# Reordering of the pipelined attention/routing step on the Pool, Activation, Vector and Tensor engines, with routing logits moved one step later

A Trainium2 kernel in raw Bass, reviewed for correctness before it was run.

## The reference

~~~python
import numpy as np
import jax
import jax.numpy as jnp
def _softmax(x, axis=-1):
    return jax.nn.softmax(x, axis=axis)
def _gelu(x):
    return jax.nn.gelu(x, approximate=True)
def _silu(x):
    return jax.nn.silu(x)
def _sigmoid(x):
    return jax.nn.sigmoid(x)
def _layernorm(x, axis=-1, eps=1e-05):
    m = jnp.mean(x, axis=axis, keepdims=True)
    v = jnp.var(x, axis=axis, keepdims=True)
    return (x - m) / jnp.sqrt(v + eps)
def _scatter_add(tgt, idx, src, axis=0):
    return tgt.at[idx].add(src)
def _segment_sum(src, seg, n):
    return jax.ops.segment_sum(src, seg, n)
kernel_name = 'mk_lm_tower_d1_tok_ids768_r4_343781'
def setup_inputs(seed: int=0):
    np.random.seed(seed)
    _w = jnp.asarray
    def _rec_inputs():
        import jax
        import jax.numpy as jnp
        _rk = jax.random.key(seed)
        x = jax.random.randint(jax.random.fold_in(_rk, 1), (8, 1024), 0, 12564, jnp.int32)
        return x
    x = _rec_inputs()
    def _L0_tok_setup():
        import jax, jax.numpy as jnp
        import numpy as np
        VOCAB = 50257
        DIM = 192
        B, S = (8, 512)
        key = jax.random.key(seed)
        k1, k2 = jax.random.split(key)
        x = jax.random.randint(k1, (B, S), 0, VOCAB, dtype=jnp.int64 if jax.config.jax_enable_x64 else jnp.int32)
        weight = jax.random.normal(k2, (VOCAB, DIM), dtype=jnp.float32)
        return {'x': x, 'weight': weight}
    _L0_tok_all = _L0_tok_setup()
    _L0_tok_in = {k: v for k, v in _L0_tok_all.items() if k in ('weight',)}
    del _L0_tok_all
    def _L0_attn_setup():
        import jax, jax.numpy as jnp
        import numpy as np
        EMBED_DIM = 192
        SEQ_LEN = 256
        BATCH = 32
        ALPHA = 0.99
        def _decay_mask(sl: int, alpha: float) -> jnp.ndarray:
            i = jnp.arange(sl, dtype=jnp.float32)
            diff = i[:, None] - i[None, :]
            return jnp.where(diff >= 0, jnp.float32(alpha) ** diff, 0.0)
        key = jax.random.key(seed)
        k1, k2 = jax.random.split(key)
        x = jax.random.normal(k1, (BATCH, SEQ_LEN, EMBED_DIM), dtype=jnp.float32)
        W_qkv = jax.random.normal(k2, (EMBED_DIM, 3 * EMBED_DIM), dtype=jnp.float32) * EMBED_DIM ** (-0.5)
        b_qkv = jnp.zeros((3 * EMBED_DIM,), dtype=jnp.float32)
        return {'x': x, 'W_qkv': W_qkv, 'b_qkv': b_qkv}
    _L0_attn_all = _L0_attn_setup()
    _L0_attn_in = {k: v for k, v in _L0_attn_all.items() if k in ('W_qkv', 'b_qkv')}
    del _L0_attn_all
    def _L0_ffn_setup():
        import jax, jax.numpy as jnp
        import numpy as np
        DIM = 192
        NUM_EXPERTS = 8
        TOP_K = 2
        MLP_RATIO = 4
        CAPACITY_RATIO = 1.25
        key = jax.random.key(seed)
        ks = jax.random.split(key, 6)
        B, N, C = (16, 256, DIM)
        H = MLP_RATIO * C
        s_in = 1.0 / np.sqrt(C)
        s_h = 1.0 / np.sqrt(H)
        return {'x': jax.random.normal(ks[0], (B, N, C), dtype=jnp.float32), 'Wg': jax.random.normal(ks[1], (C, NUM_EXPERTS), dtype=jnp.float32) * s_in, 'W1': jax.random.normal(ks[2], (NUM_EXPERTS, C, H), dtype=jnp.float32) * s_in, 'b1': jnp.zeros((NUM_EXPERTS, H), dtype=jnp.float32), 'W2': jax.random.normal(ks[3], (NUM_EXPERTS, H, C), dtype=jnp.float32) * s_h, 'b2': jnp.zeros((NUM_EXPERTS, C), dtype=jnp.float32)}
    _L0_ffn_all = _L0_ffn_setup()
    _L0_ffn_in = {k: v for k, v in _L0_ffn_all.items() if k in ('Wg', 'W1', 'b1', 'W2', 'b2')}
    del _L0_ffn_all
    return {'x': x, 'L0_tok_weight': _L0_tok_in['weight'], 'L0_attn_W_qkv': _L0_attn_in['W_qkv'], 'L0_attn_b_qkv': _L0_attn_in['b_qkv'], 'L0_ffn_Wg': _L0_ffn_in['Wg'], 'L0_ffn_W1': _L0_ffn_in['W1'], 'L0_ffn_b1': _L0_ffn_in['b1'], 'L0_ffn_W2': _L0_ffn_in['W2'], 'L0_ffn_b2': _L0_ffn_in['b2']}
def reference(x, L0_tok_weight, L0_attn_W_qkv, L0_attn_b_qkv, L0_ffn_Wg, L0_ffn_W1, L0_ffn_b1, L0_ffn_W2, L0_ffn_b2):
    import jax
    import jax.numpy as jnp
    def _L0_tok_ref(x, weight):
        import jax, jax.numpy as jnp
        import numpy as np
        VOCAB = 50257
        DIM = 192
        B, S = (8, 512)
        return weight[x]
    def _L0_attn_ref(x, W_qkv, b_qkv):
        import jax, jax.numpy as jnp
        import numpy as np
        EMBED_DIM = 192
        SEQ_LEN = 256
        BATCH = 32
        ALPHA = 0.99
        def _decay_mask(sl: int, alpha: float) -> jnp.ndarray:
            i = jnp.arange(sl, dtype=jnp.float32)
            diff = i[:, None] - i[None, :]
            return jnp.where(diff >= 0, jnp.float32(alpha) ** diff, 0.0)
        bs, sl, d = x.shape
        qkv = x @ W_qkv + b_qkv
        q, k, v = jnp.split(qkv, 3, axis=-1)
        M = _decay_mask(sl, ALPHA)
        dim_sqrt = jnp.sqrt(jnp.float32(d))
        scores = jnp.einsum('bsd,btd->bst', q, k) / dim_sqrt * M
        return jnp.einsum('bst,btd->bsd', scores, v)
    def _L0_ffn_ref(x, Wg, W1, b1, W2, b2):
        import jax, jax.numpy as jnp
        import numpy as np
        DIM = 192
        NUM_EXPERTS = 8
        TOP_K = 2
        MLP_RATIO = 4
        CAPACITY_RATIO = 1.25
        B, N, C = x.shape
        E = W1.shape[0]
        K = TOP_K
        T = B * N
        cap = int(CAPACITY_RATIO * T * K / E)
        xf = x.reshape(T, C)
        logits = xf @ Wg
        topv, topi = jax.lax.top_k(logits, K)
        w = jax.nn.softmax(topv, axis=-1)
        priority = w[:, 0]
        order = jnp.argsort(-priority)
        e_ids = topi[order].reshape(T * K)
        w_ord = w[order].reshape(T * K)
        tok_rep = jnp.repeat(order, K)
        oh = jax.nn.one_hot(e_ids, E, dtype=jnp.int32)
        pos = (jnp.cumsum(oh, axis=0) * oh).sum(-1) - 1
        keep = pos < cap
        slot = jnp.where(keep, e_ids * cap + pos, E * cap)
        buf = jnp.zeros((E * cap + 1, C), xf.dtype).at[slot].set(xf[tok_rep])
        buf_e = buf[:E * cap].reshape(E, cap, C)
        h = jax.nn.gelu(jnp.einsum('ecd,edh->ech', buf_e, W1) + b1[:, None, :], approximate=False)
        out = jnp.einsum('ech,ehd->ecd', h, W2) + b2[:, None, :]
        out_flat = jnp.concatenate([out.reshape(E * cap, C), jnp.zeros((1, C), xf.dtype)], axis=0)
        y_assign = out_flat[slot] * (w_ord * keep.astype(xf.dtype))[:, None]
        y = jnp.zeros((T, C), xf.dtype).at[tok_rep].add(y_assign)
        return y.reshape(B, N, C)
    h = _L0_tok_ref(x, L0_tok_weight)
    h = h + _L0_attn_ref(_layernorm(h, axis=-1), L0_attn_W_qkv, L0_attn_b_qkv)
    h = h + _L0_ffn_ref(_layernorm(h, axis=-1), L0_ffn_Wg, L0_ffn_W1, L0_ffn_b1, L0_ffn_W2, L0_ffn_b2)
    return h
_drawn_inputs = setup_inputs
def setup_inputs(seed=0):
    import zlib
    import numpy as np
    out = dict(_drawn_inputs(seed))
    spreads = {'L0_attn_b_qkv': (0.0, 0.1), 'L0_ffn_b1': (0.0, 0.8), 'L0_ffn_b2': (0.0, 0.8)}
    factors = {}
    for name, (base, spread) in spreads.items():
        noise = np.random.default_rng([zlib.crc32(name.encode()), seed]).standard_normal(out[name].shape)
        drawn = base * np.exp(spread * noise) if base else spread * noise
        out[name] = jnp.asarray(drawn.astype(out[name].dtype))
    for name, factor in factors.items():
        out[name] = (out[name] * factor).astype(out[name].dtype)
    return out
~~~

## The kernel before

This version passed the check below.

Parts that the change does not touch are left out, as marked.

~~~python
from contextlib import ExitStack
import numpy as np
import concourse.bass as bass
from concourse import mybir
ALU = mybir.AluOpType
ACT = mybir.ActivationFunctionType
F32 = mybir.dt.float32
F16 = mybir.dt.float16
I32 = mybir.dt.int32
U32 = mybir.dt.uint32
AX = mybir.AxisListType
P = 128
ALPHA = 0.99
LN_EPS = 1e-5
WSCALE = 64.0
CH = 4
GT = CH * P
TM = 256
META = 8
NCONST = 688
C_ID, C_UP, C_MASK, C_ONE, C_EX, C_REG, C_TOK, C_TAB, C_PAD = 0, 128, 256, 384, 512, 520, 528, 592, 672
C_ROW, C_VAR, C_OUT, C_POW = 674, 675, 676, 678
# ... lines 23 to 41 left out
def lm_tower(nc, x, emb, w_qkv, b_qkv, wg, w1, b1, w2, b2, consts, out):
    B, S = x.shape
    T = B * S
    D = emb.shape[1]
    E = wg.shape[1]
    H = w1.shape[2]
    K = 2
    NCH = T // P
    D1 = D - P
    HM = H // P
    HB = HM // 2
    CAP = int(1.25 * T * K / E)
    NT = T * K // TM + E
    NTAB = NT + 2
    REGION = T + TM
    ROW = 2 * D + META
    MF = D
# ... lines 59 to 61 left out
    disp = nc.dram_tensor("disp", [E * REGION + TM, ROW // 2], I32, kind="Internal").ap()
    with ExitStack() as ctx:
        def sem(name):
            return ctx.enter_context(nc.semaphore(name))
        def sb(name, shape, dt):
            return ctx.enter_context(nc.sbuf_tensor(name, shape, dt))
        def psum(name, shape, dt):
            return ctx.enter_context(nc.psum_tensor(name, shape, dt))
# ... lines 70 to 314 left out
        h_ld = [ctx.enter_context(nc.semaphore(f"h_ld{w}")) for w in range(4)]
        out_st = [ctx.enter_context(nc.semaphore(f"out_st{w}")) for w in range(4)]
        slot_st = [ctx.enter_context(nc.semaphore(f"slot_st{u}")) for u in range(2)]
        row_ld = [ctx.enter_context(nc.semaphore(f"row_ld{u}")) for u in range(2)]
        out_add = ctx.enter_context(nc.semaphore("out_add"))
        pad_ld = ctx.enter_context(nc.semaphore("pad_ld"))
        PASSES = ((0, 0), (0, 2), (2, 0), (1, 1), (3, 1))
# ... lines 322 to 324 left out
        block = ctx.enter_context(nc.Block())
        def ge(eng, semaphore, value):
            if isinstance(value, int) and value <= 0:
                return
# ... lines 329 to 340 left out
        ADD_FREE = 64
        FREE = 16
        @block.sync
        def _(sp):
# ... lines 345 to 363 left out
            for e in range(E):
                sp.dma_start(b2_s[:, e * D:(e + 1) * D], b2[e:e + 1, :].to_broadcast([P, D])).then_inc(s_b2_ld, 16)
            def step(i, n, fetch, rows, attend, route, late):
                g, u, b = 4 * i + n, n % 2, 2 * i + n // 2
                if attend and u == 0:
# ... lines 369 to 383 left out
                if attend:
                    sp.wait_ge(s_h2_ok, CH * g + CH)
                    sp.dma_start(out[bass.ds(g * GT, GT), :].rearrange("(c p) d -> p c d", p=P),
                                 hr[n % 4][:, :, :]).then_inc(out_st[n % 4], 16)
            sp.wait_ge(out_add, ADD_FREE)
            pipeline(sp, step)
# ... lines 390 to 409 left out
        def _(pool):
# ... lines 411 to 421 left out
            for q in range(ADD_FREE // 16):
                pool.dma_start(out[T + q * D1:T + (q + 1) * D1, :], out_zero[0:D1, 0, :]).then_inc(out_add, 16)
            def gather(i, n):
                g, u, w, before = 4 * i + n, n % 2, n % 4, i + n // 4
                if n >= 2:
                    pool.wait_ge(h_ld[(n - 2) % 4], 16 * CH * (i + (n - 2) // 4 + 1))
                    settle(pool)
                pool.tensor_copy(idg[u][:, :], ids[:, bass.ds(g * CH, CH)]).then_inc(s_idg_ok, 1)
                pool.wait_ge(s_idg_ok, g + 1)
                ge(pool, s_x2n_ok, CH * (g - 3))
                pool.wait_ge(out_st[w], 16 * before + FREE)
                settle(pool)
                for c in range(CH):
                    pool.indirect_dma_start(hr[w][:, c, :], None, emb[:, :],
                                            bass.IndirectOffsetOnAxis(ap=idg[u][:, c:c + 1], axis=0))\
                        .then_inc(h_ld[w], 16)
            def deviation(g, n):
                mv_ok, var_ok, rstd_ok, shift_ok = ((s_mv_ok, s_var_ok, s_rstd_ok, s_shift_ok),
# ... lines 440 to 444 left out
                pool.tensor_scalar(neg_mean[n][:, :], mv[n][:, :, 0], -1.0, None, ALU.mult).then_inc(var_ok, 1)
                pool.wait_ge(var_ok, 2 * g + 2)
                pool.tensor_tensor(rstd[n][:, :], var[n][:, :], minus_half, ALU.pow).then_inc(rstd_ok, 1)
                pool.wait_ge(rstd_ok, g + 1)
                pool.tensor_tensor(shift[n][:, :], neg_mean[n][:, :], rstd[n][:, :], ALU.mult).then_inc(shift_ok, 1)
            def low_rows(g, u):
                pool.wait_ge(s_xh_ok, g + 1)
                pool.tensor_tensor(xs[u][:, :, 2 * P:3 * P], xn[u][:, :, 0:P], xs[u][:, :, 0:P], ALU.subtract)\
                    .then_inc(s_xl_ok, 1)
                pool.tensor_tensor(xs[u][:, :, D:D + D1 - 1], xn[u][:, :, P:D - 1], xs[u][:, :, P:D - 1],
                                   ALU.subtract).then_inc(s_xl_ok, 1)
            def scatter(u, k):
                for c in range(CH):
                    pool.indirect_dma_start(disp[:, :], bass.IndirectOffsetOnAxis(ap=slot[u][:, k, c:c + 1], axis=0),
                                            x2i[u][:, c, :], None).then_inc(slot_st[u], 16)
            def step(i, n, fetch, rows, attend, route, late):
                g, u, b = 4 * i + n, n % 2, 2 * i + n // 2
                v = 1 - u
                if fetch:
                    gather(i, n + 2)
                if rows:
                    low_rows(g + 1, v)
                if route:
                    deviation(g - 1, 1)
                if late:
                    pool.wait_ge(s_x2l_ok, 2 * (g - 1))
                    pool.wait_ge(s_wt_ok, 5 * (g - 1))
                    pool.wait_ge(s_slot_ok, g - 1)
                    settle(pool)
                    scatter(u, 0)
                if fetch:
                    deviation(g + 2, 0)
                if late:
                    scatter(u, 1)
            pool.wait_ge(s_ids_ok, 1)
            gather(0, 0)
            deviation(0, 0)
            pipeline(pool, step)
            for w in range(4):
                pool.wait_ge(out_st[w], 8 * B + FREE)
            with pool.Fori(0, NT // 2) as i:
                for u in range(2):
                    j = 2 * i + u
# ... lines 488 to 501 left out
        def _(act):
            act.wait_ge(s_w_bias, 32)
            act.activation(v_s[:, 0:2, :], wst[:, :, 2 * D:3 * D], ACT.Copy, scale=WSCALE).then_inc(s_v_h, 1)
            act.wait_ge(s_w_a, 1)
            act.activation(a_s[:, 0:2, :], ps_q[:, :, 0:2 * P], ACT.Copy, scale=WSCALE / D ** 0.5).then_inc(s_w_ah, 1)
            act.wait_ge(s_g_bias, 32)
            act.activation(g_s[:, 0:2, :], g_st[:, :, :], ACT.Copy, scale=WSCALE).then_inc(s_g_h, 1)
            def step(i, n, fetch, rows, attend, route, late):
                g, u, b = 4 * i + n, n % 2, 2 * i + n // 2
                v = 1 - u
                states = list(range(4 * u, min(4 * u + 4, 7)))
                def state(k):
                    act.wait_ge(s_s32_ok, 7 * b + k + 1)
                    act.copy(ss[k % CH][:, 0:2, 0:D], s32[:, :, :]).then_inc(s_sh_ok, 1)
                def normalise(g, n, src, dst):
                    shift_ok, xn_ok = ((s_shift_ok, s_xn_ok), (s_shift2_ok, s_x2n_ok))[n]
                    act.wait_ge(shift_ok, g + 1)
                    for c in range(CH):
                        act.activation(dst[:, c, 0:D - 1], src[:, c, 0:D - 1], ACT.Identity, bias=shift[n][:, c:c + 1],
                                       scale=rstd[n][:, c:c + 1]).then_inc(xn_ok, 1)
                def high_sums(a):
                    act.wait_ge(s_z_done, CH * g + 2 * a + 2)
                    act.copy(zs[:, 0:2, 2 * a * P:2 * (a + 1) * P], ps_z[a]).then_inc(s_zh_ok, 1)
                if rows:
                    ge(act, s_xl_ok, 2 * g)
                    normalise(g + 1, 0, hr[(n + 1) % 4], xn[v])
                if attend:
                    ge(act, s_z_done, CH * g)
                    for a in range(2):
                        act.wait_ge(s_q_full, 2 * g + a + 1)
                        act.activation(qs[:, a, :], ps_q[:, a, :], ACT.Copy, scale=1.0 / WSCALE).then_inc(s_qh_ok, 1)
                if rows:
                    act.wait_ge(s_xn_ok, CH * g + 2 * CH)
                    ge(act, s_z_done, CH * g)
                    act.activation(xs[v][:, :, 0:D - 1], xn[v][:, :, 0:D - 1], ACT.Copy).then_inc(s_xh_ok, 1)
                if attend:
                    state(states[0])
                    for a in range(2):
                        act.wait_ge(s_pt_ok, 2 * g + a + 1)
                        act.copy(ps[:, 0, 2 * a:2 * a + 2, :], pt[:, 2 * a:2 * a + 2, :]).then_inc(s_ph_ok, 1)
                    state(states[1])
                if late:
                    act.wait_ge(s_gap_ok, g - 1)
                    act.activation(egap[:, :], gap[:, :], ACT.Exp, scale=1.0 / WSCALE).then_inc(s_egap_ok, 1)
                if attend:
                    ge(act, s_a_full, 2 * g)
                    high_sums(0)
                    state(states[2])
                if rows:
                    act.wait_ge(s_tp_full, g + 2)
                    act.copy(xt[v][:, :, :], ps_t[:, 0:3, :]).then_inc(s_tp_a, 1)
                if route:
                    ge(act, s_x2l_ok, 2 * (g - 1))
                    normalise(g - 1, 1, hr[(n - 1) % 4], x2n)
                    act.wait_ge(s_x2n_ok, CH * g)
                    act.wait_ge(slot_st[v], 16 * K * CH * (b - 1 + u) + FREE)
                    act.activation(x2s[v][:, :, 0:D - 1], x2n[:, :, 0:D - 1], ACT.Copy).then_inc(s_x2h_ok, 1)
                if attend and u == 1:
                    act.wait_ge(s_e_bias, 32 * b + 32)
                    act.activation(w1_s[:, bass.ds(b * W1C, 2 * H)], w1_st[:, :, :].rearrange("p a n -> p (a n)"),
                                   ACT.Copy, scale=WSCALE).then_inc(s_e_h1, 1)
                if attend:
                    high_sums(1)
                    for k in states[3:]:
                        state(k)
                if attend and u == 1:
                    act.activation(w2_s[:, bass.ds(b * W2C, HM * D)], w2_st[:, :], ACT.Copy, scale=WSCALE)\
                        .then_inc(s_e_h2, 1)
                if route:
                    act.wait_ge(s_tp2_full, g)
                    act.copy(x2t[:, :, :], ps_t[:, 0:3, :]).then_inc(s_tp2_a, 1)
            pipeline(act, step)
            with act.Fori(0, NT) as j:
                for m in range(HB):
                    act.wait_ge(s_t_h, HB * j + m + 1)
                    act.activation(h32[:, 2 * m:2 * m + 2, :].rearrange("p a b -> p (a b)"), ps_h[m], ACT.Gelu,
                                   scale=1.0 / WSCALE).then_inc(s_t_gelu, 1)
                    act.activation(hs[:, 0, 2 * m:2 * m + 2, :].rearrange("p a b -> p (a b)"), ps_h[m], ACT.Gelu,
                                   scale=1.0 / WSCALE).then_inc(s_t_hh, 1)
        @block.vector
        def _(dve):
            dve.wait_ge(s_x_ld, 16)
            dve.tensor_copy(x_rowsf[:, :], x_rows[:, :]).then_inc(s_xf_ok, 1)
            dve.wait_ge(s_c_ld, 16)
            dve.tensor_copy(ident16[:, :], ident).then_inc(s_c_16, 1)
            dve.tensor_copy(upper16[:, :], cst[:, C_UP:C_UP + P]).then_inc(s_c_16, 1)
            dve.tensor_copy(ones16[:, :], ones).then_inc(s_c_16, 1)
            dve.tensor_copy(tok_i[:, :], cst[:, C_TOK:C_TOK + NCH]).then_inc(s_c_init, 1)
            dve.memset(hotsum[:, :], 0.0).then_inc(s_c_init, 1)
            dve.memset(hotsum16[:, :], 0.0).then_inc(s_c_init, 1)
            for u in range(2):
                for c in range(CH):
                    dve.tensor_copy(xn[u][:, c, D - 1:D], row_scale).then_inc(s_c_init, 1)
                dve.memset(x2s[u][:, :, D - 1:D], 1.0).then_inc(s_c_init, 1)
                dve.memset(x2s[u][:, :, 2 * P - 1:2 * P], 0.0).then_inc(s_c_init, 1)
            for c in range(CH):
                dve.memset(ss[c][:, :, :], 0.0).then_inc(s_c_init, 1)
            NINIT = 3 + 2 * (CH + 2) + CH
# ... lines 600 to 617 left out
            dve.wait_ge(s_v_h, 1)
            dve.scalar_tensor_tensor(v_s[:, 2:4, :], wst[:, :, 2 * D:3 * D], WSCALE, v_s[:, 0:2, :],
                                     ALU.mult, ALU.subtract).then_inc(s_v_l, 1)
            dve.wait_ge(s_w_ah, 1)
            dve.scalar_tensor_tensor(a_s[:, 2:4, :], ps_q[:, :, 0:2 * P], WSCALE / D ** 0.5, a_s[:, 0:2, :],
                                     ALU.mult, ALU.subtract).then_inc(s_w_al, 1)
            dve.wait_ge(s_g_ld, 64)
            for b in range(2):
                dve.tensor_tensor(g_st[:, b, :], g_st[:, b, :], g_last[:, :], ALU.subtract).then_inc(s_g_sub, 1)
            dve.wait_ge(s_g_h, 1)
            dve.scalar_tensor_tensor(g_s[:, 2:4, :], g_st[:, :, :], WSCALE, g_s[:, 0:2, :],
                                     ALU.mult, ALU.subtract).then_inc(s_g_l, 1)
            def statistics(g, n, src):
                bn_ok, mv_ok = ((s_bn_ok, s_mv_ok), (s_bn2_ok, s_mv2_ok))[n]
                for c in range(CH):
# ... lines 633 to 641 left out
            def experts_low(e):
                dve.wait_ge(s_e_h1, e + 1)
                dve.scalar_tensor_tensor(w1_s[:, bass.ds(e * W1C + 2 * H, 2 * H)],
                                         w1_st[:, :, :].rearrange("p a n -> p (a n)"), WSCALE,
                                         w1_s[:, bass.ds(e * W1C, 2 * H)], ALU.mult, ALU.subtract).then_inc(s_e_l1, 1)
                dve.wait_ge(s_e_h2, e + 1)
                dve.scalar_tensor_tensor(w2_s[:, bass.ds(e * W2C + HM * D, HM * D)], w2_st[:, :], WSCALE,
                                         w2_s[:, bass.ds(e * W2C, HM * D)], ALU.mult, ALU.subtract).then_inc(s_e_l2, 1)
            def state(b, k):
                dve.wait_ge(s_s_full, 7 * b + k + 1)
                ge(dve, s_sl_ok, 7 * b + k)
# ... lines 653 to 657 left out
            def low_state(b, k):
                dve.wait_ge(s_sh_ok, 7 * b + k + 1)
                dve.tensor_tensor(ss[k % CH][:, 2:4, 0:D], s32[:, :, :], ss[k % CH][:, 0:2, 0:D], ALU.subtract)\
                    .then_inc(s_sl_ok, 1)
            def best_two(g, u):
                dve.wait_ge(s_lg_full, g + 1)
                dve.tensor_copy(lg[:, :, :], ps_lg).then_inc(s_lg_ok, 1)
                dve.wait_ge(s_lg_ok, g + 1)
                settle(dve)
                for c in range(CH):
                    dve.max(top[:, c, :], lg[:, c, :]).then_inc(s_top_ok, 1)
                for c in range(CH):
                    dve.wait_ge(s_top_ok, CH * g + c + 1)
                    settle(dve)
                    dve.max_index(topi[:, c, :], top[:, c, :], lg[:, c, :]).then_inc(s_topi_ok, 1)
                dve.tensor_tensor(gap[:, :], top[:, :, 1], top[:, :, 0], ALU.subtract).then_inc(s_gap_ok, 1)
                dve.wait_ge(s_topi_ok, CH * g + CH)
                dve.tensor_copy(topf[:, :, :], topi[:, :, 0:2].rearrange("p c k -> p k c")).then_inc(s_topf_ok, 1)
# ... lines 676 to 680 left out
                dve.wait_ge(s_hot_ok, 2 * g + 2)
                dve.tensor_tensor(hot16[:, :, :], hot[:, 0, :, :], hot[:, 1, :, :], ALU.add).then_inc(s_hot16_ok, 1)
                dve.tensor_tensor(assigned[:, bass.ds(g * CH * E, CH * E)], hot[:, 0, :, :].rearrange("p c e -> p (c e)"),
                                  hot[:, 1, :, :].rearrange("p c e -> p (c e)"), ALU.add).then_inc(s_hot16_ok, 1)
            def places(g, u, b):
                dve.wait_ge(s_egap_ok, g + 1)
                dve.tensor_scalar(egap1[:, :], egap[:, :], 1.0, None, ALU.add).then_inc(s_eg1_ok, 1)
                dve.wait_ge(s_eg1_ok, g + 1)
                settle(dve)
# ... lines 690 to 693 left out
                dve.tensor_copy(x2f[u][:, :, MF + 1], prio[:, bass.ds(g * CH, CH)]).then_inc(s_wt_ok, 1)
                dve.tensor_tensor(x2f[u][:, :, MF + 2], egap[:, :], prio[:, bass.ds(g * CH, CH)], ALU.mult)\
                    .then_inc(s_wt_ok, 1)
                dve.tensor_copy(x2f[u][:, :, MF + 3], topf[:, 0, :]).then_inc(s_wt_ok, 1)
                dve.tensor_copy(x2i[u][:, :, MF], tok_i[:, bass.ds(g * CH, CH)]).then_inc(s_wt_ok, 1)
                dve.wait_ge(s_pl_full, g + 1)
                dve.tensor_tensor(place[:, :, :], ps_pl, cst[:, C_REG:C_REG + E].unsqueeze(1).to_broadcast([P, CH, E]),
                                  ALU.add).then_inc(s_place_ok, 1)
                dve.tensor_reduce(hotred[:, :], hot16[:, :, :].rearrange("p c e -> p e c"), AX.X, ALU.add)\
                    .then_inc(s_hred_ok, 1)
                dve.wait_ge(s_place_ok, g + 1)
# ... lines 705 to 711 left out
                dve.wait_ge(s_hsum_ok, g + 1)
                dve.tensor_copy(hotsum16[:, :], hotsum[:, :]).then_inc(s_hs16_ok, 1)
                dve.wait_ge(s_slotf_ok, g + 1)
                dve.tensor_copy(slot[u][:, :, :], slotf[:, :, :]).then_inc(s_slot_ok, 1)
            def step(i, n, fetch, rows, attend, route, late):
                g, u, b = 4 * i + n, n % 2, 2 * i + n // 2
                v = 1 - u
                def low_sums(a):
                    dve.wait_ge(s_zh_ok, 2 * g + a + 1)
                    dve.tensor_tensor(zs[:, 2:4, 2 * a * P:2 * (a + 1) * P], ps_z[a],
                                      zs[:, 0:2, 2 * a * P:2 * (a + 1) * P], ALU.subtract).then_inc(s_zl_ok, 1)
                def outputs(a):
                    dve.wait_ge(s_a_full, 2 * g + a + 1)
                    for c in range(2 * a, 2 * a + 2):
                        dve.scalar_tensor_tensor(hr[n % 4][:, c, :], ps_y[a][:, c % 2, 0:D], out_scale, hr[n % 4][:, c, :],
                                                 ALU.mult, ALU.add).then_inc(s_h2_ok, 1)
                if attend:
                    for a in range(2):
                        dve.wait_ge(s_qh_ok, 2 * g + a + 1)
                        dve.scalar_tensor_tensor(qs[:, 2 + a, :], ps_q[:, a, :], 1.0 / WSCALE, qs[:, a, :],
                                                 ALU.mult, ALU.subtract).then_inc(s_ql_ok, 1)
                    state(b, 4 * u)
                if route:
                    statistics(g - 1, 1, hr[(n - 1) % 4])
                if attend:
                    for a in range(2):
                        dve.wait_ge(s_p_full, g + 1)
                        dve.tensor_tensor(pt[:, 2 * a:2 * a + 2, :], ps_p[:, 2 * a:2 * a + 2, :],
                                          tri.unsqueeze(1).to_broadcast([P, 2, P]), ALU.mult).then_inc(s_pt_ok, 1)
                    low_state(b, 4 * u)
                    for a in range(2):
                        dve.wait_ge(s_ph_ok, 2 * g + a + 1)
                        dve.tensor_tensor(ps[:, 1, 2 * a:2 * a + 2, :], pt[:, 2 * a:2 * a + 2, :],
                                          ps[:, 0, 2 * a:2 * a + 2, :], ALU.subtract).then_inc(s_pl_ok, 1)
                    state(b, 4 * u + 1)
                    low_state(b, 4 * u + 1)
                    low_sums(0)
                    state(b, 4 * u + 2)
                    low_state(b, 4 * u + 2)
                if late:
                    places(g - 2, u, b - 1)
                if attend and u == 0:
                    state(b, 3)
                if fetch:
                    dve.wait_ge(h_ld[(n + 2) % 4], 16 * CH * (i + (n + 2) // 4 + 1))
                    statistics(g + 2, 0, hr[(n + 2) % 4])
                if attend:
                    low_sums(1)
                    if u == 0:
                        low_state(b, 3)
                if route:
                    dve.wait_ge(s_x2h_ok, g)
                    dve.tensor_tensor(x2s[v][:, :, 2 * P:3 * P], x2n[:, :, 0:P], x2s[v][:, :, 0:P], ALU.subtract)\
                        .then_inc(s_x2l_ok, 1)
                    dve.tensor_tensor(x2s[v][:, :, D:D + D1 - 1], x2n[:, :, P:D - 1], x2s[v][:, :, P:D - 1],
                                      ALU.subtract).then_inc(s_x2l_ok, 1)
                if attend:
                    outputs(0)
                    outputs(1)
                if attend and u == 1:
                    experts_low(b)
                if route:
                    best_two(g - 1, v)
                if attend:
                    if u == 0:
                        experts(b)
                    dve.wait_ge(s_h2_ok, CH * g + CH)
            dve.wait_ge(h_ld[0], 16 * CH)
            statistics(0, 0, hr[0])
            pipeline(dve, step)
            done = [0]
            def link(ins):
                done[0] += 1
                ins.then_inc(s_n_ok, 1)
                dve.wait_ge(s_n_ok, done[0])
            def by_tile(ap):
                return ap.unsqueeze(1).to_broadcast([P, NTAB, E])
            def by_expert(ap):
                return ap.unsqueeze(2).to_broadcast([P, NTAB, E])
            tab_n = cst[:, C_TAB:C_TAB + NTAB]
            dve.wait_ge(s_n_full, 1)
            link(dve.tensor_copy(cnt[:, :], ps_n))
            link(dve.tensor_tensor(padf[:, :], cnt[:, :], cst[:, C_REG:C_REG + E], ALU.add))
            dve.tensor_copy(pad_i[:, :], padf[:, :]).then_inc(s_pad_ok, 1)
            link(dve.tensor_reduce(over[:, 0:1], cnt[:, :], AX.X, ALU.max))
            link(dve.tensor_scalar(over[:, 1:2], over[:, 0:1], float(CAP), None, ALU.is_gt))
            link(dve.tensor_copy(over_i[:, :], over[:, 1:2]))
# ... lines 799 to 819 left out
            with dve.If(too_many != 0):
# ... lines 821 to 832 left out
                NP = 24
                with dve.Fori(0, NP) as r:
                    STEPS = 7
# ... lines 836 to 859 left out
                NK = T.bit_length()
# ... lines 861 to 895 left out
            with dve.Fori(0, NT // 2) as i:
                for u in range(2):
# ... lines 898 to 929 left out
                    for b in range(2):
                        dve.wait_ge(s_t_o, j + 1)
                        dve.scalar_tensor_tensor(osum[u][:, b, :], ps_o[b], 1.0 / WSCALE, b2_s[:, bass.ds(e * D, D)],
                                                 ALU.mult, ALU.add).then_inc(s_t_osum, 1)
        @block.tensor
        def _(pe):
# ... lines 936 to 938 left out
            def step(i, n, fetch, rows, attend, route, late):
                g, u, b = 4 * i + n, n % 2, 2 * i + n // 2
                v = 1 - u
                def turn(src, full):
                    for a in range(3):
                        for c in range(CH):
                            last = pe.transpose(ps_t[:, a, c * P:(c + 1) * P], src[:, c, a * P:(a + 1) * P], ident16[:, :])
                    last.then_inc(full, 1)
                def state(k):
                    c = k % CH
                    ge(pe, s_s32_ok, 7 * b + k)
                    for q, (l, r) in enumerate(((0, 0), (2, 0), (0, 1))):
                        lhs = xs[u][:, c, l * P:(l + 1) * P]
                        if r == 0:
# ... lines 953 to 960 left out
                def products(c):
                    for n, (q, r) in enumerate(PASSES):
                        last = pe.matmul(ps_p[:, c, :], xt[u][:, r, c * P:(c + 1) * P], qs[:, q, c * P:(c + 1) * P],
                                         start=(n == 0), stop=(n == 4))
                    if c == CH - 1:
                        last.then_inc(s_p_full, 1)
                def sums(c):
                    k = 4 * u + c
                    ge(pe, s_pl_ok, 2 * g + c // 2 + 1)
                    if k > 0:
                        pe.wait_ge(s_sl_ok, 7 * b + k)
                    for a in range(2):
                        ops = [(xs[u][:, c, 0:P], ps[:, 0, c, :]), (xs[u][:, c, 2 * P:3 * P], ps[:, 0, c, :]),
                               (xs[u][:, c, 0:P], ps[:, 1, c, :])] if a == 0 else \
                              [(xs[u][:, c, P:2 * P], ps[:, 0, c, :]), (xs[u][:, c, P:2 * P], ps[:, 1, c, :])]
                        if k > 0:
                            ops += [(ss[(k - 1) % CH][:, l, a * P:(a + 1) * P], qs[:, q, c * P:(c + 1) * P])
                                    for l, q in PASSES6]
                        for n, (l, r) in enumerate(ops):
                            last = pe.matmul(ps_z[c // 2][:, a, (c % 2) * P:(c % 2 + 1) * P], l, r, start=(n == 0), stop=(n == len(ops) - 1))
                    last.then_inc(s_z_done, 1)
                def output(c):
                    if c % 2 == 0:
                        pe.wait_ge(s_zl_ok, 2 * g + c // 2 + 1)
                        ge(pe, s_h2_ok, CH * g)
                    for n, (w, z) in enumerate(PASSES6):
                        last = pe.matmul(ps_y[c // 2][:, c % 2, 0:D], zs[:, z, c * P:(c + 1) * P], v_s[:, w, :],
                                         start=(n == 0), stop=(n == 5))
                    if c % 2:
                        last.then_inc(s_a_full, 1)
                if attend:
                    pe.wait_ge(s_tp_a, g + 1)
                    ge(pe, s_zl_ok, 2 * g)
                    for a in range(2):
                        for n, (w, r) in enumerate(PASSES):
                            last = pe.matmul(ps_q[:, a, :], a_s[:, w, a * P:(a + 1) * P], xt[u][:, r, :],
                                             start=(n == 0), stop=(n == 4))
                        last.then_inc(s_q_full, 1)
                    state(4 * u)
                if attend:
                    pe.wait_ge(s_ql_ok, 2 * g + 2)
                    ge(pe, s_h2_ok, CH * g)
                    for c in range(CH):
                        products(c)
                if late:
                    pe.wait_ge(s_hot16_ok, 2 * (g - 1))
                    for c in range(CH):
                        ops = [(ones16[:, :], hotsum16[:, :])] + [(ones16[:, :], hot16[:, a, :]) for a in range(c)] + \
                              [(upper16[:, :], hot16[:, c, :])]
                        for n, (l, r) in enumerate(ops):
                            last = pe.matmul(ps_pl[:, c, :], l, r, start=(n == 0), stop=(n == len(ops) - 1))
                    last.then_inc(s_pl_full, 1)
                if attend:
                    state(4 * u + 1)
                    sums(0)
                    sums(1)
                if rows:
                    pe.wait_ge(s_xl_ok, 2 * g + 4)
                    ge(pe, s_tp2_a, g - 1)
                    turn(xs[v], s_tp_full)
                if attend:
                    state(4 * u + 2)
                    sums(2)
                    sums(3)
                    if u == 0:
                        state(3)
                    output(0)
                    output(1)
                if route:
                    pe.wait_ge(s_x2l_ok, 2 * g)
                    if rows:
                        pe.wait_ge(s_tp_a, g + 2)
                    turn(x2s[v], s_tp2_full)
                if attend:
                    output(2)
                    output(3)
                if route:
                    pe.wait_ge(s_tp2_a, g)
                    for c in range(CH):
                        for n, (w, r) in enumerate(PASSES):
                            last = pe.matmul(ps_lg[:, c, :], x2t[:, r, c * P:(c + 1) * P], g_s[:, w, :],
                                             start=(n == 0), stop=(n == 4))
                    last.then_inc(s_lg_full, 1)
            def attention_weights():
                pe.wait_ge(s_w_bias, 32)
                for t in range(2):
                    for m in range(2):
                        rm, c0 = (P, D1)[m], t * D + m * P
                        pe.transpose(ps_q[0:rm, t, m * 2 * P:m * 2 * P + P], wst[:, 0, c0:c0 + rm], ident)
                        last = pe.transpose(ps_q[0:rm, t, m * 2 * P + P:m * 2 * P + D], wst[0:D1, 1, c0:c0 + rm],
                                            ident[0:D1, 0:D1])
                last.then_inc(s_w_tr, 1)
                pe.wait_ge(s_w_trc, 8)
                for b in range(2):
                    pe.matmul(ps_q[:, b, 0:2 * P], wqk_t[:, 0, 0, b * P:(b + 1) * P], wqk_t[:, 1, 0, :],
                              start=True, stop=False)
                    last = pe.matmul(ps_q[:, b, 0:2 * P], wqk_t[0:D1, 0, 1, b * P:(b + 1) * P], wqk_t[0:D1, 1, 1, :],
                                     start=False, stop=True)
                last.then_inc(s_w_a, 1)
                pe.wait_ge(s_v_l, 1)
                pe.wait_ge(s_w_al, 1)
# ... lines 1062 to 1066 left out
            pe.wait_ge(s_hs16_ok, 2 * B)
            pe.matmul(ps_n, ones16[:, :], hotsum16[:, :], start=True, stop=True).then_inc(s_n_full, 1)
            pe.wait_ge(s_over_ok, 1)
            too_many = pe.value_load(over_i[0:1, 0:1], min_val=0, max_val=1)
            with pe.If(too_many != 0):
                with pe.Fori(0, 24 + 1 + T.bit_length()) as r:
                    pe.wait_ge(s_b_part, r + 1)
                    pe.matmul(ps_n, ones, part_cnt[:, :], start=True, stop=True).then_inc(s_b_tot, 1)
            def turn(i, u):
                pe.wait_ge(row_ld[u], 16 * i + 16)
                for a in range(3):
                    for c in range(2):
                        last = pe.transpose(tview[:, a, c * P:(c + 1) * P], xrow[u][:, c, a * P:(a + 1) * P], ident16[:, :])
                last.then_inc(s_t_tp, 1)
            pe.wait_ge(s_m_ok, 1)
            pe.wait_ge(s_e_l1, E)
            pe.wait_ge(s_e_l2, E)
            pe.sem_inc(s_t_tp, 2)
            pe.sem_inc(s_t_hh, HB)
            pe.wait_ge(s_tp2_a, 2 * B)
            turn(0, 0)
            with pe.Fori(0, NT // 2) as i:
                for u in range(2):
# ... lines 1090 to 1092 left out
                    for m in range(HM):
                        if m % 2 == 0:
                            pe.wait_ge(s_t_hh, HB * j + m // 2 + 1)
                        for n, (a, r) in enumerate(PASSES):
                            last = pe.matmul(ps_h[m // 2][:, (m % 2) * TM:(m % 2 + 1) * TM],
                                             w1_s[:, bass.ds(e * W1C + a * H + m * P, P)], xtt[:, r, :],
                                             start=(n == 0), stop=(n == 4))
                        if m % 2:
                            last.then_inc(s_t_h, 1)
                    turn(i + u, 1 - u)
                    pe.wait_ge(s_t_osum, 2 * j + 2)
                    for m in range(HM):
                        if m % 2 == 0:
                            pe.wait_ge(s_t_hl, HB * j + m // 2 + 1)
                        for b in range(2):
                            for n, (v, w) in enumerate(((0, 0), (1, 0), (0, 1))):
                                last = pe.matmul(ps_o[b], hs[:, v, m, b * P:(b + 1) * P],
                                                 w2_s[:, bass.ds(e * W2C + w * HM * D + m * D, D)],
                                                 start=(m == 0 and n == 0), stop=(m == HM - 1 and n == 2))
                    last.then_inc(s_t_o, 1)
def kernel(x, L0_tok_weight, L0_attn_W_qkv, L0_attn_b_qkv, L0_ffn_Wg, L0_ffn_W1, L0_ffn_b1, L0_ffn_W2, L0_ffn_b2):
    import concourse.bacc as bacc
    from concourse.bass_utils import run_bass_kernel_spmd
    nc = bacc.Bacc("TRN2", target_bir_lowering=False, num_devices=1)
    B, S = x.shape
    T, D, E = B * S, L0_tok_weight.shape[1], L0_ffn_Wg.shape[1]
    consts = constants(T, E, T + TM, T * 2 // TM + E + 2)
    arrays, args = {}, []
    for name, a in (("x", x), ("emb", L0_tok_weight), ("w_qkv", L0_attn_W_qkv), ("b_qkv", L0_attn_b_qkv),
# ... lines 1122 to 1125 left out
        args.append(nc.dram_tensor("in_" + name, a.shape, mybir.dt.from_np(a.dtype), kind="ExternalInput").ap())
    out = nc.dram_tensor("out_0", (T + TM, D), F32, kind="ExternalOutput").ap()
# ... lines 1128 to 1131 left out
~~~

## The change

The change re-times one step of the software pipeline that handles a 512-token group. The transpose and logits of the second normalised activations move from the end of step g (group g-1) to the middle of step g+1, so the Tensor engine does not stall on the Vector engine's low half. `best_two` and `places` for group g-2 now run in the same step, and each engine's queue is reordered to match. Gathers and first-layernorm statistics for group g+2 move later in the step, behind work that is nearer the critical path.

~~~diff
--- before.py
+++ after.py
@@ -459,14 +459,14 @@
                                             x2i[u][:, c, :], None).then_inc(slot_st[u], 16)
             def step(i, n, fetch, rows, attend, route, late):
                 g, u, b = 4 * i + n, n % 2, 2 * i + n // 2
                 v = 1 - u
-                if fetch:
-                    gather(i, n + 2)
                 if rows:
                     low_rows(g + 1, v)
                 if route:
                     deviation(g - 1, 1)
+                if fetch:
+                    gather(i, n + 2)
                 if late:
                     pool.wait_ge(s_x2l_ok, 2 * (g - 1))
                     pool.wait_ge(s_wt_ok, 5 * (g - 1))
                     pool.wait_ge(s_slot_ok, g - 1)
@@ -535,42 +535,42 @@
                     ge(act, s_z_done, CH * g)
                     act.activation(xs[v][:, :, 0:D - 1], xn[v][:, :, 0:D - 1], ACT.Copy).then_inc(s_xh_ok, 1)
                 if attend:
                     state(states[0])
+                if late:
+                    act.wait_ge(s_tp2_full, g - 1)
+                    act.copy(x2t[:, :, :], ps_t[:, 0:3, :]).then_inc(s_tp2_a, 1)
+                if attend:
                     for a in range(2):
                         act.wait_ge(s_pt_ok, 2 * g + a + 1)
                         act.copy(ps[:, 0, 2 * a:2 * a + 2, :], pt[:, 2 * a:2 * a + 2, :]).then_inc(s_ph_ok, 1)
                     state(states[1])
-                if late:
-                    act.wait_ge(s_gap_ok, g - 1)
-                    act.activation(egap[:, :], gap[:, :], ACT.Exp, scale=1.0 / WSCALE).then_inc(s_egap_ok, 1)
-                if attend:
                     ge(act, s_a_full, 2 * g)
                     high_sums(0)
                     state(states[2])
                 if rows:
                     act.wait_ge(s_tp_full, g + 2)
                     act.copy(xt[v][:, :, :], ps_t[:, 0:3, :]).then_inc(s_tp_a, 1)
+                if late:
+                    act.wait_ge(s_gap_ok, g - 1)
+                    act.activation(egap[:, :], gap[:, :], ACT.Exp, scale=1.0 / WSCALE).then_inc(s_egap_ok, 1)
+                if attend:
+                    high_sums(1)
                 if route:
                     ge(act, s_x2l_ok, 2 * (g - 1))
                     normalise(g - 1, 1, hr[(n - 1) % 4], x2n)
                     act.wait_ge(s_x2n_ok, CH * g)
                     act.wait_ge(slot_st[v], 16 * K * CH * (b - 1 + u) + FREE)
                     act.activation(x2s[v][:, :, 0:D - 1], x2n[:, :, 0:D - 1], ACT.Copy).then_inc(s_x2h_ok, 1)
+                if attend:
+                    for k in states[3:]:
+                        state(k)
                 if attend and u == 1:
                     act.wait_ge(s_e_bias, 32 * b + 32)
                     act.activation(w1_s[:, bass.ds(b * W1C, 2 * H)], w1_st[:, :, :].rearrange("p a n -> p (a n)"),
                                    ACT.Copy, scale=WSCALE).then_inc(s_e_h1, 1)
-                if attend:
-                    high_sums(1)
-                    for k in states[3:]:
-                        state(k)
-                if attend and u == 1:
                     act.activation(w2_s[:, bass.ds(b * W2C, HM * D)], w2_st[:, :], ACT.Copy, scale=WSCALE)\
                         .then_inc(s_e_h2, 1)
-                if route:
-                    act.wait_ge(s_tp2_full, g)
-                    act.copy(x2t[:, :, :], ps_t[:, 0:3, :]).then_inc(s_tp2_a, 1)
             pipeline(act, step)
             with act.Fori(0, NT) as j:
                 for m in range(HB):
                     act.wait_ge(s_t_h, HB * j + m + 1)
@@ -748,37 +748,35 @@
                     low_sums(0)
                     state(b, 4 * u + 2)
                     low_state(b, 4 * u + 2)
                 if late:
-                    places(g - 2, u, b - 1)
-                if attend and u == 0:
-                    state(b, 3)
-                if fetch:
-                    dve.wait_ge(h_ld[(n + 2) % 4], 16 * CH * (i + (n + 2) // 4 + 1))
-                    statistics(g + 2, 0, hr[(n + 2) % 4])
+                    best_two(g - 2, u)
                 if attend:
                     low_sums(1)
                     if u == 0:
+                        state(b, 3)
+                if late:
+                    places(g - 2, u, b - 1)
+                if attend:
+                    outputs(0)
+                    if u == 0:
                         low_state(b, 3)
+                    outputs(1)
                 if route:
                     dve.wait_ge(s_x2h_ok, g)
                     dve.tensor_tensor(x2s[v][:, :, 2 * P:3 * P], x2n[:, :, 0:P], x2s[v][:, :, 0:P], ALU.subtract)\
                         .then_inc(s_x2l_ok, 1)
                     dve.tensor_tensor(x2s[v][:, :, D:D + D1 - 1], x2n[:, :, P:D - 1], x2s[v][:, :, P:D - 1],
                                       ALU.subtract).then_inc(s_x2l_ok, 1)
-                if attend:
-                    outputs(0)
-                    outputs(1)
+                if fetch:
+                    dve.wait_ge(h_ld[(n + 2) % 4], 16 * CH * (i + (n + 2) // 4 + 1))
+                    statistics(g + 2, 0, hr[(n + 2) % 4])
                 if attend and u == 1:
                     experts_low(b)
-                if route:
-                    best_two(g - 1, v)
                 if attend:
                     if u == 0:
                         experts(b)
                     dve.wait_ge(s_h2_ok, CH * g + CH)
-            dve.wait_ge(h_ld[0], 16 * CH)
-            statistics(0, 0, hr[0])
             pipeline(dve, step)
             done = [0]
             def link(ins):
                 done[0] += 1
@@ -996,28 +994,29 @@
                             last = pe.matmul(ps_q[:, a, :], a_s[:, w, a * P:(a + 1) * P], xt[u][:, r, :],
                                              start=(n == 0), stop=(n == 4))
                         last.then_inc(s_q_full, 1)
                     state(4 * u)
+                if late:
+                    pe.wait_ge(s_x2l_ok, 2 * (g - 1))
+                    turn(x2s[u], s_tp2_full)
                 if attend:
                     pe.wait_ge(s_ql_ok, 2 * g + 2)
                     ge(pe, s_h2_ok, CH * g)
                     for c in range(CH):
                         products(c)
+                    state(4 * u + 1)
                 if late:
-                    pe.wait_ge(s_hot16_ok, 2 * (g - 1))
+                    pe.wait_ge(s_tp2_a, g - 1)
                     for c in range(CH):
-                        ops = [(ones16[:, :], hotsum16[:, :])] + [(ones16[:, :], hot16[:, a, :]) for a in range(c)] + \
-                              [(upper16[:, :], hot16[:, c, :])]
-                        for n, (l, r) in enumerate(ops):
-                            last = pe.matmul(ps_pl[:, c, :], l, r, start=(n == 0), stop=(n == len(ops) - 1))
-                    last.then_inc(s_pl_full, 1)
-                if attend:
-                    state(4 * u + 1)
+                        for k, (w, r) in enumerate(PASSES):
+                            last = pe.matmul(ps_lg[:, c, :], x2t[:, r, c * P:(c + 1) * P], g_s[:, w, :],
+                                             start=(k == 0), stop=(k == 4))
+                    last.then_inc(s_lg_full, 1)
+                if attend:
                     sums(0)
                     sums(1)
                 if rows:
                     pe.wait_ge(s_xl_ok, 2 * g + 4)
-                    ge(pe, s_tp2_a, g - 1)
                     turn(xs[v], s_tp_full)
                 if attend:
                     state(4 * u + 2)
                     sums(2)
@@ -1025,23 +1024,19 @@
                     if u == 0:
                         state(3)
                     output(0)
                     output(1)
-                if route:
-                    pe.wait_ge(s_x2l_ok, 2 * g)
-                    if rows:
-                        pe.wait_ge(s_tp_a, g + 2)
-                    turn(x2s[v], s_tp2_full)
+                if late:
+                    pe.wait_ge(s_hot16_ok, 2 * (g - 1))
+                    for c in range(CH):
+                        ops = [(ones16[:, :], hotsum16[:, :])] + [(ones16[:, :], hot16[:, a, :]) for a in range(c)] + \
+                              [(upper16[:, :], hot16[:, c, :])]
+                        for k, (l, r) in enumerate(ops):
+                            last = pe.matmul(ps_pl[:, c, :], l, r, start=(k == 0), stop=(k == len(ops) - 1))
+                    last.then_inc(s_pl_full, 1)
                 if attend:
                     output(2)
                     output(3)
-                if route:
-                    pe.wait_ge(s_tp2_a, g)
-                    for c in range(CH):
-                        for n, (w, r) in enumerate(PASSES):
-                            last = pe.matmul(ps_lg[:, c, :], x2t[:, r, c * P:(c + 1) * P], g_s[:, w, :],
-                                             start=(n == 0), stop=(n == 4))
-                    last.then_inc(s_lg_full, 1)
             def attention_weights():
                 pe.wait_ge(s_w_bias, 32)
                 for t in range(2):
                     for m in range(2):
~~~

## The check

The check is the build for the chip, then a run in the instruction-level simulator with its race detector on. The run must end, and the outputs must be finite and agree with the reference within bounds. The ways it can end:

A. it passes
B. a data race: two accesses to the same memory (SBUF, PSUM or DRAM) that nothing orders, a PSUM bank conflict among them
C. a semaphore race: a wait that different increments can meet, or an increment or clear that is not ordered with a wait and can change what the wait sees
D. deadlock or hang: instructions wait on each other for ever, whether the build finds the cycle, the simulator stops, or the run times out
E. NaN or inf turns up in an output or on the way
F. wrong values: finite, but they differ from the reference by more than the check allows
G. a read of memory that was never written or still holds another tile's data, or an access out of bounds
H. the build refuses the kernel: no space, an operand or instruction that the hardware rules do not allow, or a check of the builder such as low-precision accumulation
I. the chip stops the program with an error

## The review, before the run

Sizes: T = 8192, GT = 512, so there are 16 groups. `pipeline` is not shown. `gather(i, n + 2)` under `fetch` must produce group 1, so it starts with a step at n = -1 (g = -1). Group 0 is handled by hand before `pipeline`.

**First-group prologue (least trust).** Before the change, group 0 had two matching halves:
- Pool: `gather(0, 0)`, `deviation(0, 0)`, `pipeline(pool, step)`.
- Vector: `dve.wait_ge(h_ld[0], 16 * CH)`, `statistics(0, 0, hr[0])`, `pipeline(dve, step)`.

The change keeps the Pool half and deletes both Vector lines. No other hunk adds them back: the Vector hunk is 37 lines to 35, the next hunk is offset by exactly two, and the earlier hunks are balanced. The only remaining n = 0 call is `statistics(g + 2, 0, hr[(n + 2) % 4])`, whose first g + 2 is 1.

Could `pipeline` contain a step at n = -2 that covers group 0? Then the earlier version would have gathered group 0 twice and pushed `h_ld[0]` and `s_mv_ok` past their counts. That version passed, so this is very unlikely.

Tracing the start:
- Pool issues four gathers into `hr[0]`, so `h_ld[0]` reaches 64. It then enters `deviation(0, 0)`, which reads `mv[0]` written by the Vector engine. It must wait on `s_mv_ok` for group 0 (the wait is in elided lines). `s_mv_ok` is 0.
- Vector goes straight to step n = -1. `attend`, `route` and `late` have no group to work on, so it reaches `fetch`: `dve.wait_ge(h_ld[(n + 2) % 4], ...)`, that is `h_ld[1]` >= 64.
- `h_ld[1]` is first raised by `gather(0, 1)`, which Pool issues inside its own step -1, after `deviation(0, 0)`.
- Pool therefore waits for Vector's `s_mv_ok`, and Vector waits for Pool's `h_ld[1]`.
- Activation waits in `normalise(0, ...)` for `s_shift_ok` >= 1. Tensor waits for `s_xl_ok` >= 2.

Nothing can break this cycle. Pool's new order inside step -1 adds a second block: `low_rows(0, 0)` now precedes the gather and needs `s_xh_ok`, which needs `s_shift_ok` from group 0's deviation. Even if Vector got through, `s_mv_ok` would stay one group short of its absolute thresholds.

**Rest of the reorder, taken on its own.**
- `ps_t`: the late `turn(x2s[u], s_tp2_full)` follows `s_tp_a >= g + 1`. The later `turn(xs[v], ...)` follows `pe.wait_ge(s_tp2_a, g - 1)` before the logits. Safe.
- `x2s`: group g-2 has parity u, while Activation writes `x2s[v]` for g-1. Reuse is held by `slot_st`, whose scatter follows `s_slot_ok`, hence the logits and the transpose. Safe.
- `x2t`: one copy per late step. The next copy follows the next `s_tp2_full`, which Tensor raises after its earlier logits. Safe.
- `hot16`, `hotsum16`: Vector order is still `places(g-3)`, `best_two(g-2)`, `places(g-2)`. `places` waits for `s_pl_full` before `hot16` is overwritten. Safe.
- Activation/Tensor/Vector cycle: `egap` needs `s_gap_ok` from `best_two`, which needs `s_lg_full`, which needs the early `x2t` copy. The order is acyclic.
- `places` needs `s_pl_full`, which Tensor raises after `output(1)`. What that needs of Vector, such as `low_sums(0)` and `low_state(b, 4 * u + 2)`, comes earlier on Vector. Safe.
- `gather` after `deviation(g-1, 1)`: its waits on `out_st` and `s_x2n_ok` are for work of group g-2 that is issued in earlier steps, and its wait on `h_ld` is for an earlier gather. Safe.
- `s_tp2_a` totals 16, matching `pe.wait_ge(s_tp2_a, 2 * B)`.
- Shapes, dtypes, flags and arithmetic are unchanged. No new operand forms reach the build.

The setup ahead of the stall is unchanged, so no race or stale read should be reported first.

Chances: A 2%, B 2%, C 1%, D 92%, E 0.5%, F 1%, G 1%, H 0.5%, I 0%.
Forecast: D.

## The result

The version deadlocked.

~~~text
DeadlockException: Deadlock detected!
simulate(): machine quiescent with 56 timeline(s) still parked — deadlock:
  core 0 I-1148: parked on SemWait { wait: SyncWait { sync_type: semaphore, id: 213, ant_name: Some("shift_ok"), wait_mode: sem_ge_imm, wait_value: Some(1), wait_reg: None }, receive_overhead_ns: 8 }
  core 0 I-1149: parked on DeviceAcquire { device: Engine { engine: Activation, component: WAIT_STAGE }, role: OTHER, parts: DeviceParts { mask: 65535, mode: 0 } }
  core 0 I-1150: parked on DeviceAcquire { device: Engine { engine: Activation, component: WAIT_STAGE }, role: OTHER, parts: DeviceParts { mask: 65535, mode: 0 } }
  core 0 I-1151: parked on DeviceAcquire { device: Engine { engine: Activation, component: WAIT_STAGE }, role: OTHER, parts: DeviceParts { mask: 65535, mode: 0 } }
  core 0 I-1153: parked on DeviceAcquire { device: Engine { engine: Activation, component: WAIT_STAGE }, role: OTHER, parts: DeviceParts { mask: 65535, mode: 0 } }
  core 0 I-1155: parked on DeviceAcquire { device: Engine { engine: Activation, component: WAIT_STAGE }, role: OTHER, parts: DeviceParts { mask: 65535, mode: 0 } }
  core 0 I-1157: parked on DeviceAcquire { device: Engine { engine: Activation, component: WAIT_STAGE }, role: OTHER, parts: DeviceParts { mask: 65535, mode: 0 } }
  core 0 I-1158: parked on DeviceAcquire { device: Engine { engine: Activation, component: WAIT_STAGE }, role: OTHER, parts: DeviceParts { mask: 65535, mode: 0 } }
  core 0 I-1159: parked on DeviceAcquire { device: Engine { engine: Activation, component: WAIT_STAGE }, role: OTHER, parts: DeviceParts { mask: 65535, mode: 0 } }
  core 0 I-1166: parked on DeviceAcquire { device: Engine { engine: Activation, component: ISSUE_QUEUE }, role: OTHER, parts: DeviceParts { mask: 65535, mode: 0 } }
  core 0 I-1757: parked on SemWait { wait: SyncWait { sync_type: semaphore, id: 216, ant_name: Some("h_ld1"), wait_mode: sem_ge_imm, wait_value: Some(64), wait_reg: None }, receive_overhead_ns: 7 }
  core 0 I-1758: parked on DeviceAcquire { device: Engine { engine: DVE, component: WAIT_STAGE }, role: OTHER, parts: DeviceParts { mask: 65535, mode: 0 } }
  core 0 I-1759: parked on DeviceAcquire { device: Engine { engine: DVE, component: WAIT_STAGE }, role: OTHER, parts: DeviceParts { mask: 65535, mode: 0 } }
  core 0 I-1760: parked on DeviceAcquire { device: Engine { engine: DVE, component: WAIT_STAGE }, role: OTHER, parts: DeviceParts { mask: 65535, mode: 0 } }
  core 0 I-1762: parked on DeviceAcquire { device
~~~

## The repair

A later version passed the same check. Against the failing version:

~~~diff
--- before.py
+++ after.py
@@ -770,18 +770,20 @@
                 if fetch:
                     dve.wait_ge(h_ld[(n + 2) % 4], 16 * CH * (i + (n + 2) // 4 + 1))
                     statistics(g + 2, 0, hr[(n + 2) % 4])
                 if attend and u == 1:
                     experts_low(b)
                 if attend:
                     if u == 0:
                         experts(b)
                     dve.wait_ge(s_h2_ok, CH * g + CH)
+            dve.wait_ge(h_ld[0], 16 * CH)
+            statistics(0, 0, hr[0])
             pipeline(dve, step)
             done = [0]
             def link(ins):
                 done[0] += 1
                 ins.then_inc(s_n_ok, 1)
                 dve.wait_ge(s_n_ok, done[0])
             def by_tile(ap):
                 return ap.unsqueeze(1).to_broadcast([P, NTAB, E])
             def by_expert(ap):
~~~

## Why

The fault is the loss of two Vector lines just before `pipeline(dve, step)`: `dve.wait_ge(h_ld[0], 16 * CH)` and `statistics(0, 0, hr[0])`. They were the Vector half of the prologue for group 0. The Pool half stayed: `gather(0, 0)`, then `deviation(0, 0)`, then `pipeline(pool, step)`.

Inside the pipeline the only first-layernorm statistics are `statistics(g + 2, 0, hr[(n + 2) % 4])`. The first `fetch` step has g = -1, so the first group served there is 1. No line computes `mv[0]` for group 0.

The order in code is as follows.

- Pool: `gather(0, 0)` raises `h_ld[0]`. `deviation(0, 0)` comes next and must end with the increment of `s_shift_ok`. The gather of group 1 into `hr[1]`, the first to raise `h_ld[1]`, comes later, in step g = -1.
- Vector: the place where `statistics(0, 0, hr[0])` stood is empty. The first pipeline wait reached is `dve.wait_ge(h_ld[(n + 2) % 4], 16 * CH * (i + (n + 2) // 4 + 1))`. With i = 0 and n = -1 this is `h_ld[1]` at 16 · 4 · 1 = 64.
- Activation: `normalise(g + 1, 0, ...)` at g = -1 waits with `act.wait_ge(shift_ok, g + 1)` for group 0, so for the value 1.

Pool's `deviation(0, 0)` needs the statistics that Vector no longer issues. Vector waits for the gather that Pool issues only after that `deviation`. Activation waits for the `shift` that `deviation` never delivers.

The message shows two of these three waits with the same numbers: `shift_ok` with `wait_value: Some(1)` and `h_ld1` with `wait_value: Some(64)`. The entries parked on `WAIT_STAGE` and `ISSUE_QUEUE` are not semaphore waits; they fit instructions queued behind the parked ones on the same engines.

The repair adds back exactly the two lines and nothing else. `statistics(0, 0, hr[0])` gives `deviation(0, 0)` its mean and variance, and the wait ahead of it orders the reads of `hr[0]` after its four gathers. This cures the fault: the missing work is done again, and the check passes.

Everything else in the change stands unaltered in the passing version: the later `gather`, the later transpose and logits, `best_two(g - 2, u)` and the Activation order. None of it caused the failure. In particular, Pool's `low_rows` ahead of `gather` is harmless once group 0 has its statistics.

The evidence leaves two points open. The printed message breaks off before any line that can be tied to Pool or the Tensor engine, and the wait at the head of `deviation` is in lines left out. That Pool parks there on `s_mv_ok` is inferred. The body of `pipeline` is also left out; that the first step has g = -1 rests on the wait values and on which groups the prologue covers.

## On a chip

It would hang on a chip as well: Vector, Pool and Activation would wait on semaphores that are raised only by instructions behind those same waits. This rests on the code, and on the Trainium skill's page "Debugging Trainium Hangs", which lists an unsatisfiable set of semaphore waits as a cause of hangs; a chip run was not run.

## The review in hindsight

The review was right in both cause and letter. The deciding step was to compare the prologues of two engines instead of only the reordered loop body: it noted that Pool keeps `gather(0, 0)` and `deviation(0, 0)` while the change "deletes both Vector lines". It then checked from the hunk sizes that no other hunk puts them back.

It also closed the natural objection, that the hidden `pipeline` might start a step earlier. The passing version would then have handled group 0 twice and overshot its counts.

The waits it predicted, `h_ld[1]` at 64 and `s_shift_ok` at 1, are the two that the message prints. The "second block" it saw in Pool's new order is a consequence only. The repair keeps that order and passes, so it would not have stopped the kernel by itself.

## What to carry to other kernels

When a software pipeline is reordered, check the prologue of every engine as well as the loop body: each first group handled by hand needs its producer and its consumer still present. Substitute the first trip's real indices into every wait and name the instruction that raises that semaphore. Here a stage that looks ahead by two groups covers group 1 at the earliest, so group 0 hung on two lines outside the loop.
